# A change to a kernel

A Trainium2 kernel in raw Bass. Each change is traced through the code before it is run; then its result is given, and at the end why.

## The inputs

The reference program's inputs, by name, type and shape:

~~~text
x: float32 [2, 1024, 256]
ctx_1024: float32 [2, 77, 256]
mask_BxS2_bf1: bool [2, 77]
mask_Bx1x1xS2_ik0: int32 [2, 1, 1, 77]
L0_attn_Wq: float32 [256, 256]
L0_attn_Wk: float32 [256, 256]
L0_attn_Wv: float32 [256, 256]
L0_attn_Wo: float32 [256, 256]
L0_attn_W_down_kv: float32 [256, 64]
L0_attn_W_up_k: float32 [64, 256]
L0_attn_W_up_v: float32 [64, 256]
L0_xattn_Wq: float32 [256, 256]
L0_xattn_bq: float32 [256]
L0_xattn_Wk: float32 [256, 256]
L0_xattn_bk: float32 [256]
L0_xattn_Wv: float32 [256, 256]
L0_xattn_bv: float32 [256]
L0_xattn_Wo: float32 [256, 256]
L0_xattn_bo: float32 [256]
L0_ffn_w1: float32 [1024, 256]
L0_ffn_b1: float32 [1024]
L0_ffn_w2: float32 [256, 1024]
L0_ffn_b2: float32 [256]
L1_attn_Wq: float32 [256, 256]
L1_attn_bq: float32 [256]
L1_attn_Wk: float32 [256, 256]
L1_attn_bk: float32 [256]
L1_attn_Wv: float32 [256, 256]
L1_attn_bv: float32 [256]
L1_attn_Wo: float32 [256, 256]
L1_attn_bo: float32 [256]
L1_attn_random_matrix: float32 [16, 64]
L1_xattn_Wq: float32 [256, 256]
L1_xattn_bq: float32 [256]
L1_xattn_Wk: float32 [256, 256]
L1_xattn_bk: float32 [256]
L1_xattn_Wv: float32 [256, 256]
L1_xattn_bv: float32 [256]
L1_xattn_Wo: float32 [256, 256]
L1_xattn_bo: float32 [256]
L1_ffn_Wg: float32 [256, 8]
L1_ffn_bg: float32 [8]
L1_ffn_W1: float32 [8, 256, 1024]
L1_ffn_b1: float32 [8, 1024]
L1_ffn_W2: float32 [8, 1024, 256]
L1_ffn_b2: float32 [8, 256]
~~~

## The kernel

This version passes the check below. Parts that the changes do not touch are left out, as marked.

~~~python
from contextlib import ExitStack
import numpy as np
import concourse.bass as bass
from concourse import mybir
F32 = mybir.dt.float32
BF16 = mybir.dt.bfloat16
U32 = mybir.dt.uint32
I32 = mybir.dt.int32
ALU = mybir.AluOpType
ACT = mybir.ActivationFunctionType
AX = mybir.AxisListType.X
P = 128
B, S, D, H = 2, 1024, 256, 16
HD = D // H
T = B * S
KD = D // P
HP = P // HD
NT = T // P
TPG = 4
NG = NT // TPG
G = TPG * P
# ... lines 22 to 26 left out
M = 64
E = 8
SLOT_TILES = 2 * NT + E - 1
# ... lines 30 to 34 left out
def wait(eng, sem, value):
    if isinstance(value, int) and value <= 0:
        return
    eng.wait_ge(sem, value)
class Steps:
    def __init__(self, eng, sem, start=0):
        self.eng, self.sem, self.n = eng, sem, start
    def did(self, ins):
        ins.then_inc(self.sem, 1)
        self.n += 1
    def wait(self):
        self.eng.wait_ge(self.sem, self.n)
# ... lines 47 to 50 left out
    def sb(self, ctx, name, shape, dt=F32):
        return ctx.enter_context(self.nc.sbuf_tensor(f"{name}_sb", list(shape), dt))
# ... lines 53 to 65 left out
class Incoming:
    def __init__(self, nc, name, copies):
        self.done, self.copies, self.started = nc.alloc_semaphore(name=name), copies, False
    def start(self, eng):
        if not self.started:
            for dst, src in self.copies:
                eng.dma_start(dst, src).then_inc(self.done, 16)
        self.started = True
    def wait(self, eng):
        eng.wait_ge(self.done, 16 * len(self.copies))
# ... lines 76 to 78 left out
def load_tokens(k, d, ahead):
# ... lines 80 to 82 left out
    with nc.Block() as block:
        @block.sync
        def _(sp):
# ... lines 86 to 90 left out
            sp.dma_start(k.hmask[:, :], d["c_hmask"]).then_inc(small_in, 16)
# ... lines 92 to 101 left out
def normalise(k, loads, keep=None, arriving=(), ahead=()):
# ... lines 103 to 107 left out
    with ExitStack() as c, nc.Block() as block:
# ... lines 109 to 156 left out
        def _(act):
            act.wait_ge(var_ready, 1)
            act.activation(std[:, :], var[:, :], ACT.Sqrt).then_inc(std_ready, 1)
            for g in range(NG):
                act.wait_ge(turned, g + 1)
                for kd in range(KD):
                    act.activation(k.xt[:, kd, g * G:(g + 1) * G], k.ps[:, 2 * (g % 2) + kd, :],
# ... lines 164 to 175 left out
def project_out(k, w, bias, attn, ahead=()):
# ... lines 177 to 180 left out
    out_ready, added = k.sem("out_ready"), k.sem("added")
    with ExitStack() as c, nc.Block() as block:
        sid = k.block
        at = k.sb(c, f"at{sid}", [P, KD, 2, G])
# ... lines 185 to 198 left out
        def _(pe):
# ... lines 200 to 207 left out
            for g in range(NG):
                if g + 1 < NG:
                    turn(g + 1)
                for j in range(TPG):
# ... lines 212 to 214 left out
                    wait(pe, added, t - TPG + 1)
# ... lines 216 to 227 left out
        def _(dve):
            for t in range(NT):
# ... lines 230 to 232 left out
                dve.tensor_tensor(k.x[:, t, :], k.x[:, t, :], k.ps[:, 4 + t % TPG, 0:D], ALU.add).then_inc(added, 1)
                if t > 0:
                    dve.wait_ge(added, t)
                    dve.bn_stats(k.stats[:, t - 1, :], k.x[:, t - 1, :])
            dve.wait_ge(added, NT)
            dve.bn_stats(k.stats[:, NT - 1, :], k.x[:, NT - 1, :])
        k.stats_known = True
def project_normalise(k, bias, attn, loads, ahead=(), arrived=()):
# ... lines 241 to 244 left out
    out_ready, added, measured = k.sem("out_ready"), k.sem("added"), k.sem("measured")
# ... lines 246 to 252 left out
    with ExitStack() as c, nc.Block() as block:
        sid = k.block
        at = k.sb(c, f"at{sid}", [P, KD, 2, G])
# ... lines 256 to 278 left out
        def _(pe):
# ... lines 280 to 288 left out
            def turn_normalised(g):
                if g < 2:
                    pe.wait_ge(at_done, KD * (3 + g))
                else:
                    pe.wait_ge(added, NT)
# ... lines 294 to 306 left out
            for g in range(NG):
                if g + 1 < NG:
                    turn(g + 1)
                for j in range(TPG):
# ... lines 311 to 313 left out
                    wait(pe, added, t - TPG + 1)
# ... lines 315 to 321 left out
        def _(act):
# ... lines 323 to 332 left out
            def copy_turned(g):
                act.wait_ge(xn_turned, g + 1)
                for kd in range(KD):
                    act.activation(k.xt[:, kd, g * G:(g + 1) * G], k.ps[:, turned_bank(g, kd), :], ACT.Copy).then_inc(xt_done, 1)
# ... lines 337 to 352 left out
        def _(dve):
            own = Steps(dve, dve_own)
            def add(t):
# ... lines 356 to 358 left out
                dve.tensor_tensor(k.x[:, t, :], k.x[:, t, :], k.ps[:, 4 + t % TPG, 0:D], ALU.add).then_inc(added, 1)
            def measure(t):
                dve.wait_ge(added, t + 1)
# ... lines 362 to 405 left out
def latent_projections(k, v_heads, fade, fade_in, stacks, later):
# ... lines 407 to 414 left out
    SLOTS = PART_SLOTS
# ... lines 416 to 423 left out
    with ExitStack() as c, nc.Block() as block:
        wsum = k.sb(c, "wsum", [P, KD, D])
        wkv = k.sb(c, "wkv", [P, KD, L])
        lat = k.sb(c, "lat", [L, T])
        rest = k.sb(c, "rest", [P, 4, G])
# ... lines 429 to 433 left out
        def _(pe):
# ... lines 435 to 442 left out
            def latent(g):
                wait(pe, lat_done, g)
                for kd in range(KD):
                    last = pe.matmul(k.ps[0:L, 4, :], wkv[:, kd, :], k.xt[:, kd, g * G:(g + 1) * G],
# ... lines 447 to 453 left out
            for g in range(NG):
                rows = slice(g * G, (g + 1) * G)
                for m in range(KD):
# ... lines 457 to 460 left out
                    for kd in range(KD):
                        last = pe.matmul(k.ps[:, m, :], k.w["L0_attn_Wq"][:, kd, m * P:(m + 1) * P],
                                         k.xt[:, kd, rows], start=kd == 0, stop=kd == KD - 1)
# ... lines 464 to 468 left out
                for m in range(KD):
                    n = 4 * g + 2 + m
                    wait(pe, faded, 2 * (n - 3))
                    pe.matmul(k.ps[:, 2 + m, :], k.wuk[:, m * P:(m + 1) * P], lat[:, rows],
# ... lines 473 to 483 left out
        def _(dve):
            own = Steps(dve, bound_own)
            dve.tensor_tensor(wsum[:, :, :], k.w["wk_t"][:, :, :], k.w["wv_t"][:, :, :], ALU.add).then_inc(wsum_ready, 1)
            def apply_fade(e):
# ... lines 488 to 494 left out
                dve.tensor_tensor_reduce(out=rest[:, e % 4, :], in0=k.ps[:, n % 4, :], in1=fade[:, side, half * G:(half + 1) * G],
# ... lines 496 to 519 left out
            own.did(dve.tensor_reduce(side_max[:, :], k.ps[0:1, 7, 0:2 * P].rearrange("p (a n) -> p a n", a=2), AX, ALU.max))
# ... lines 521 to 539 left out
        def _(act):
            def copy_latent(g):
                act.wait_ge(lat_ready, g + 1)
                act.activation(lat[:, g * G:(g + 1) * G], k.ps[0:L, 4, :], ACT.Copy).then_inc(lat_done, 1)
# ... lines 544 to 569 left out
        def _(sp):
            for e in range(NV):
# ... lines 572 to 575 left out
                scratch = stacks.q_scratch if s < 2 else stacks.k_scratch
                sp.wait_ge(part3_done, e + 1)
                rows = slice(b * D + m * P, b * D + (m + 1) * P)
                sp.dma_start(scratch[version, :, half, rows, :].rearrange("c p n -> p c n") if s < 2 else
                             scratch[version, :, rows, half * G:(half + 1) * G].rearrange("c p n -> p c n"),
# ... lines 581 to 588 left out
HEADS = 4
# ... lines 590 to 592 left out
def parts_stored(eng, stacks, count):
    for x in range(PART_SLOTS):
        eng.wait_ge(stacks.stored[x], 16 * len(range(x, count, PART_SLOTS)))
def load_stacks(eng, stacks, g, piece):
    n, half = divmod(g, 2)
    b, first = divmod(n * HEADS, H)
    rows = slice(b * D + first * HD, b * D + (first + HEADS) * HD)
    q_part, k_part = [(0, 0), (0, 1), (0, 2), (1, 0), (1, 1), (2, 0)][piece]
    dst = slice(piece, 6 * HD, 6)
    if half == 0:
        eng.dma_start(stacks.k[dst, n % 2, :, :, :].rearrange("p v h n -> p v (h n)"),
                      stacks.k_scratch[:, k_part, rows, :].rearrange("v (p h) n -> p v (h n)", h=HEADS)
                      ).then_inc(stacks.arrived[g % 3], 16)
    eng.dma_start(stacks.q[dst, g % 3, :, :, :].rearrange("p v h n -> p v (h n)"),
                  stacks.q_scratch[:, q_part, half, rows, :].rearrange("v (p h) n -> p v (h n)", h=HEADS)
                  ).then_inc(stacks.arrived[g % 3], 16)
def stacks_arrived(eng, stacks, g):
    eng.wait_ge(stacks.arrived[g % 3], 16 * sum(6 if x % 2 else 12 for x in range(g % 3, g + 1, 3)))
def latent_attention(k, v_heads, attn, decay, inner, stacks):
# ... lines 612 to 624 left out
    PARTS = 3
# ... lines 626 to 656 left out
    with ExitStack() as c, nc.Block() as block:
# ... lines 658 to 663 left out
        probs = k.sb(c, "probs", [P, HEADS, G])
        probs_d = k.sb(c, "probs_d", [P, 2, HEADS, P])
        mix = k.sb(c, "mix", [P, 2, G])
# ... lines 667 to 694 left out
        def _(pe):
            def scores(tile):
# ... lines 697 to 702 left out
                for version in range(2):
                    for half in range(2):
                        lo, hi = max(half * G, 0 if version == 0 else edge), min((half + 1) * G, edge if version == 0 else S)
                        if lo < hi:
                            last = pe.matmul(k.ps[:, 2 * (tile % 2) + half, lo - half * G:hi - half * G],
# ... lines 708 to 715 left out
            def key_scores(g, i, h):
# ... lines 717 to 720 left out
                edge = min(max(block_of(g, i) * P, 0), G)
                if edge > 0:
                    last = key_product(g, i, h, bank_of(item), 1, 0, edge, 0)
                if edge < G:
                    last = key_product(g, i, h, bank_of(item), 0, edge, G, edge)
# ... lines 726 to 789 left out
        def _(pool):
            own = Steps(pool, split_own)
            def stage_values(n):
                b, first = divmod(n * HEADS, H)
                wait(pool, summed, (n - 1) * 2 * QT)
                pool.tensor_copy(vh[:, n % 2, :, :, 0:HD], v_heads[:, b * H + first:b * H + first + HEADS, :, :]).then_inc(v_staged, 1)
# ... lines 796 to 829 left out
        def _(dve):
            def weight(g):
                b, first = divmod(g // 2 * HEADS, H)
# ... lines 833 to 837 left out
                dve.tensor_tensor(attn[:, t:t + TPG, first * HD:(first + HEADS) * HD].rearrange("p j (h d) -> p j h d", d=HD),
                                  o[:, :, :, 0:HD], inv[:, g % 2, :, :].unsqueeze(3).to_broadcast([P, TPG, HEADS, HD]),
                                  ALU.mult).then_inc(weighted, 1)
            def window(tile):
                g, x = divmod(tile, TILES)
                off = (QT - 1 - g % 2 * TPG - x % TPG) * P
                return slice(off, off + S)
# ... lines 845 to 869 left out
            def clipped_path():
                own = Steps(dve, clip_own)
                def clipped_highest(tile):
# ... lines 873 to 884 left out
                    dve.tensor_reduce(peak[:, g % 2, x:x + 1], junk[:, 0, :], AX, ALU.max).then_inc(peaked, 1)
# ... lines 886 to 895 left out
                def clip_unit(g, i, h):
# ... lines 897 to 900 left out
                    if h < HEADS:
                        fall, top = decay[:, off:off + G], wide[:, h, :, :].rearrange("p j n -> p (j n)")
                        low, high = junk[:, 0, 0:G], junk[:, 0, G:2 * G]
                    else:
# ... lines 905 to 908 left out
                        low, high = [junk[:, 0, y * G:(y + 1) * G].rearrange("p (h n) -> p h n", h=HEADS) for y in range(2)]
# ... lines 910 to 968 left out
    o.tiles = [k.sb(c, f"ctx{sid}", [P, KD, B * C]), k.sb(c, f"bq{sid}", [P, KD]), k.sb(c, f"bk{sid}", [P, KD]),
               k.sb(c, f"bv{sid}", [C, D]), k.sb(c, f"mask{sid}", [P, B * C], mask.dtype), k.sb(c, f"fill{sid}", [P, P]),
               k.sb(c, f"keymask{sid}", [C, B], mask.dtype)]
# ... lines 972 to 976 left out
def cross_attention(k, attn, wq, wk, wv, operands, later, ternary=None):
    nc = k.nc
    k.next_block()
    own_sem = k.sem("own")
# ... lines 981 to 989 left out
    PAIR = 2
    SLOTS = KD * PAIR
    UNITS = NG * SLOTS
    VW = 32
    PARTS = 3
# ... lines 995 to 999 left out
    with ExitStack() as c, nc.Block() as block:
# ... lines 1001 to 1007 left out
        parity = k.sb(c, f"parity{sid}", [P, PAIR])
# ... lines 1009 to 1012 left out
        kb = k.sb(c, f"kb{sid}", [P, PAIR, KD, B * C])
        va = k.sb(c, f"va{sid}", [C, B, H, VW])
        qt = k.sb(c, f"qt{sid}", [P, KD, T])
# ... lines 1016 to 1018 left out
        peak_t = k.sb(c, f"peakt{sid}", [P, T], BF16)
        pt = k.sb(c, f"pt{sid}", [C, 2, RG, G])
        inv = k.sb(c, f"inv{sid}", [P, 2, H])
        mix = k.sb(c, f"mix{sid}", [P, 2, SLOTS, G])
# ... lines 1023 to 1039 left out
        def _(pe):
# ... lines 1041 to 1049 left out
            def project(n):
# ... lines 1051 to 1054 left out
                for kd in range(KD):
                    last = pe.matmul(k.ps[:, q_bank(n), :], wq[:, kd, m * P:(m + 1) * P],
                                     k.xt[:, kd, g * G:(g + 1) * G], start=kd == 0, stop=kd == KD - 1)
                last.then_inc(q_ready, 1)
            def scores(t, half):
# ... lines 1060 to 1068 left out
                for kd in range(KD):
                    for r in range(2 * half, 2 * half + 2):
                        rows = slice(32 * r, 32 * r + 32)
                        last = pe.matmul(k.ps[:, 2 * set_of(t, half) + r % 2, kd * PAIR * C:(kd + 1) * PAIR * C],
                                         qt[rows, kd, t * P:(t + 1) * P], kb[rows, :, kd, b * C:(b + 1) * C],
# ... lines 1074 to 1084 left out
            def key_scores(n):
                g, s = divmod(n, SLOTS)
                b, (kd, j) = g * TPG // QT, divmod(s, PAIR)
                tokens = slice(g * G, (g + 1) * G)
# ... lines 1089 to 1091 left out
                for r in range(RG):
                    rows = slice(32 * r, 32 * r + 32)
                    pe.matmul(k.ps[0:C, r, :], kb[rows, j, kd, b * C:(b + 1) * C], qt[rows, kd, tokens],
# ... lines 1095 to 1097 left out
                for r in range(RG):
                    rows = slice(32 * r, 32 * r + PARTS * SLOTS)
                    last = pe.matmul(k.ps[0:C, r, :], minus_one[rows, s, :], peak_t[rows, tokens],
# ... lines 1101 to 1103 left out
            def mix_values(n):
                g, s = divmod(n, SLOTS)
                b, (kd, j) = g * TPG // QT, divmod(s, PAIR)
# ... lines 1107 to 1110 left out
                for r in range(RG):
                    last = pe.matmul(k.ps[VW * r:VW * (r + 1), 6, :], va[:, b, kd * HP + PAIR * r + j, :], pt[:, n % 2, r, :],
                                     start=True, stop=True)
                last.then_inc(mixed, 1)
            def turn_mix(t):
# ... lines 1116 to 1121 left out
                for s in range(SLOTS):
                    kd, j = divmod(s, PAIR)
                    heads = k.ps[:, turn_bank(t), :].rearrange("p (a r j x) -> p a r j x", a=KD, r=RG, j=PAIR)[:, kd, :, j, :]
# ... lines 1125 to 1193 left out
        def _(dve):
# ... lines 1195 to 1199 left out
            own.did(dve.tensor_reduce(parity[:, :], k.hmask[:, :].rearrange("p (a j) -> p j a", j=PAIR), AX, ALU.add))
# ... lines 1201 to 1218 left out
            for j in range(PAIR):
# ... lines 1220 to 1225 left out
            def highest(t, half):
# ... lines 1227 to 1233 left out
                dve.tensor_reduce(peak[:, t % TPG, 2 * half:2 * half + 2, :],
                                  k.ps[:, bank:bank + 2, 0:SLOTS * C].rearrange("p r (s n) -> p r s n", n=C),
                                  AX, ALU.max).then_inc(peaked, 1)
# ... lines 1237 to 1261 left out
        def _(act):
            def copy_q(n):
                g, m = divmod(n, KD)
                act.wait_ge(q_ready, n + 1)
                act.activation(qt[:, m, g * G:(g + 1) * G], k.ps[:, q_bank(n), :], ACT.Identity,
                               bias=bq_sb[:, m:m + 1]).then_inc(q_done, 1)
            def copy_peaks(g):
                act.wait_ge(peaks_turned, g + 1)
                act.activation(peak_t[:, g * G:(g + 1) * G], k.ps[:, 7, :], ACT.Copy).then_inc(peaks_copied, 1)
# ... lines 1271 to 1305 left out
def ternary_ffn(k, w1q, w2q, winv, b1, b2):
# ... lines 1307 to 1315 left out
    hq_ready, h_turned, hqt_done, down_ready, added = (
        k.sem("hq_ready"), k.sem("h_turned"), k.sem("hqt_done"), k.sem("down_ready"), k.sem("added"))
    even_h, odd_h = k.sem("even_h"), k.sem("odd_h")
    NF = F // 512
    with ExitStack() as c, nc.Block() as block:
# ... lines 1321 to 1342 left out
        def root(own, out, s, v, r, tmp, raw):
            own.did(own.eng.reciprocal(r, raw))
            own.wait()
            own.did(own.eng.tensor_tensor(tmp, v, r, ALU.mult))
            own.wait()
            own.did(own.eng.tensor_tensor(s, tmp, raw, ALU.add))
            own.wait()
            own.did(own.eng.tensor_scalar(tmp, s, 0.5, None, ALU.mult))
            own.wait()
            own.did(own.eng.reciprocal(out, tmp))
            own.wait()
        def quant_scales(own, peak_, rms_, winv_):
            dve = own.eng
# ... lines 1356 to 1368 left out
        def y_ready(eng, t):
            eng.wait_ge(odd_y if t % 2 else even_y, t // 2 + 1)
        @block.vector
        def _(dve):
# ... lines 1373 to 1392 left out
            for t in range(NT):
                y_ready(dve, t)
                own.did(dve.tensor_reduce(peak[:, t:t + 1], y[:, t, :], AX, ALU.max, apply_absolute_value=True))
            own.wait()
            quant_scales(own, peak, rms, winv[:, 0:1])
            def highest(t):
                dve.wait_ge(gelu_done, t + 1)
                own.did(dve.tensor_reduce(peak2[:, t:t + 1], hh[:, t, :], AX, ALU.max, apply_absolute_value=True))
# ... lines 1401 to 1425 left out
            for t in range(NT):
# ... lines 1427 to 1430 left out
                dve.scalar_tensor_tensor(out=k.x[:, t, :], in0=k.ps[:, 6 + t % 2, 0:D], scalar=xinv[:, t:t + 1],
                                         in1=k.x[:, t, :], op0=ALU.mult, op1=ALU.add).then_inc(added, 1)
# ... lines 1433 to 1494 left out
        def _(pe):
# ... lines 1496 to 1515 left out
            k.spin(pe, 0, 9)
            def turn_h(t):
                pe.wait_ge(hq_ready, t + 1)
                wait(pe, hqt_done, t - 1)
                for f in range(FT):
                    last = pe.transpose(psb[:, 2 + t % 2, f * P:(f + 1) * P], hq[:, t % 2, f * P:(f + 1) * P], identb[:, :])
                last.then_inc(h_turned, 1)
            turn_h(0)
            turn_h(1)
            for t in range(NT):
                pe.wait_ge(hqt_done, t + 1)
                wait(pe, added, t - 1)
                for f in range(FT):
                    last = pe.matmul(k.ps[:, 6 + t % 2, 0:D], hqt[:, t % 2, f, :], w2q[:, f, :],
                                     start=f == 0, stop=f == FT - 1)
                last.then_inc(down_ready, 1)
                if t + 2 < NT:
                    turn_h(t + 2)
    k.stats_known = False
def feature_operands(k, c, d):
    room = [k.sb(c, "l_bq", [P, KD]), k.sb(c, "l_bk", [P, KD]), k.sb(c, "l_bv", [P, D]), k.sb(c, "l_r8", [P, M])]
    loads = [(room[0][:, :], d["L1_attn_bq"]), (room[1][:, :], d["L1_attn_bk"]),
             (room[2][:, :], d["L1_attn_bv"].partition_broadcast(P))]
    return room, loads + [(room[3][h * HD:(h + 1) * HD, :], d["L1_attn_random_matrix"]) for h in range(HP)]
def feature_attention(k, attn, wq, wk, wv, operands):
    nc = k.nc
    k.next_block()
    own_sem, operands_done = k.sem("own"), k.sem("operands_done")
    proj_ready, proj_done = k.sem("proj_ready"), k.sem("proj_done")
    v_ready, v_done = k.sem("v_ready"), k.sem("v_done")
    x_ready, negated, exp_done, feat_done = (
        k.sem("x_ready"), k.sem("negated"), k.sem("exp_done"), k.sem("feat_done"))
    kv_used, kv_copied, kv_turned, kv_done = k.sem("kv_used"), k.sem("kv_copied"), k.sem("kv_turned"), k.sem("kv_done")
    mixed, mix_copied, mix_turned = k.sem("mixed"), k.sem("mix_copied"), k.sem("mix_turned")
    floored, inverted, weighted = k.sem("floored"), k.sem("inverted"), k.sem("weighted")
    VW = 32
    RG = 4
    PAIR = 2
    FLOOR = 1e-6 * 256.0
    KU = NT
    QU = NG * TPG
    LATE = TPG + 3
    TAIL_BANKS = [7, 0, 2, 4]
    with ExitStack() as c, nc.Block() as block:
        bq_sb, bk_sb, bv_sb, r8 = operands
        mask4 = k.sb(c, "l_mask4", [P, 4])
        parity = k.sb(c, "l_parity", [P, PAIR])
        rbd4 = k.sb(c, "l_rbd4", [P, 4, M])
        rbd2 = k.sb(c, "l_rbd2", [P, PAIR, M])
        pj = k.sb(c, "l_pj", [P, 2, KD, G])
        va = k.sb(c, "l_va", [P, NT, H, VW])
        low = k.sb(c, "l_low", [P, 3, 2 * 512])
        kp = k.sb(c, "l_kp", [P, 3, 2, KD, 4, M])
        qp = k.sb(c, "l_qp", [P, 2, KD, RG, G])
        kvt = k.sb(c, "l_kvt", [P, B, KD, PAIR * M])
        kv = k.sb(c, "l_kv", [P, B, KD, RG, PAIR * VW])
        mix = k.sb(c, "l_mix", [P, 2, TPG, G])
        den = k.sb(c, "l_den", [P, 2, H])
        inv = k.sb(c, "l_inv", [P, 2, H])
        def turn_bank(t):
            return TAIL_BANKS[t % TPG] if t >= NT - TPG else 7
        @block.tensor
        def _(pe):
            def project(n, w):
                g, m = divmod(n % (KD * NG), KD)
                wait(pe, proj_done, n - 1)
                for kd in range(KD):
                    last = pe.matmul(k.ps[:, 4 + m, :], w[:, kd, m * P:(m + 1) * P],
                                     k.xt[:, kd, g * G:(g + 1) * G], start=kd == 0, stop=kd == KD - 1)
                last.then_inc(proj_ready, 1)
            def values(t):
                wait(pe, v_done, t)
                for kd in range(KD):
                    last = pe.matmul(k.ps[:, 6, 0:D], k.xt[:, kd, t * P:(t + 1) * P], wv[:, kd, :],
                                     start=kd == 0, stop=kd == KD - 1)
                last.then_inc(v_ready, 1)
            def key_features(t):
                g, j = divmod(t, TPG)
                if j == 0:
                    pe.wait_ge(proj_done, KD * (g + 1))
                wait(pe, feat_done, t - 1)
                for kd in range(KD):
                    for a in range(2):
                        rows = slice(64 * a, 64 * a + 64)
                        last = pe.matmul(k.ps[:, 2 * (t % 2) + a, kd * 4 * M:(kd + 1) * 4 * M],
                                         pj[rows, g % 2, kd, j * P:(j + 1) * P],
                                         rbd4[rows, :, :].rearrange("p h m -> p (h m)"), start=True, stop=True)
                last.then_inc(x_ready, 1)
            def key_value(t):
                b, q = divmod(t, QT)
                pe.wait_ge(feat_done, t + 1)
                pe.wait_ge(v_done, t + 1)
                if q == 0:
                    wait(pe, kv_copied, b)
                for kd in range(KD):
                    for j in range(PAIR):
                        s = kd * PAIR + j
                        for r in range(RG):
                            last = pe.matmul(k.ps[VW * r:VW * (r + 1), 7, s * M:(s + 1) * M],
                                             va[:, t, kd * HP + PAIR * r + j, :], kp[:, t % 3, r // 2, kd, 2 * (r % 2) + j, :],
                                             start=q == 0 and s == 0, stop=q == QT - 1, skip_group_check=True)
                last.then_inc(kv_used, 1)
            for m in range(KD):
                project(m, wk)
            pe.wait_ge(operands_done, 1)
            for t in range(NT):
                g, j = divmod(t, TPG)
                key_features(t)
                values(t)
                if 1 <= j <= KD:
                    n = KD * (g + 1) + j - 1
                    project(n, wk if g + 1 < NG else wq)
                if t > 1:
                    key_value(t - 2)
            def query_features(n):
                g, u = divmod(n - KU, TPG)
                kd, half = divmod(u, 2)
                if u == 0:
                    pe.wait_ge(proj_done, KD * (NG + g + 1))
                wait(pe, feat_done, n - 1)
                for r in range(2 * half, 2 * half + 2):
                    rows = slice(32 * r, 32 * r + 32)
                    last = pe.matmul(k.ps[:, 2 * (n % 2) + r % 2, :], rbd2[rows, :, :].rearrange("p h m -> p (h m)"),
                                     pj[rows, g % 2, kd, :], start=True, stop=True)
                last.then_inc(x_ready, 1)
            def mix_values(n):
                g, u = divmod(n - KU, TPG)
                b, (kd, half) = g * TPG // QT, divmod(u, 2)
                pe.wait_ge(feat_done, n + 1)
                wait(pe, mix_copied, n - KU)
                if n == KU:
# ... lines 1647 to 1672 left out
                            last = pe.transpose(k.ps[:, 6, (b * KD + kd) * P:(b * KD + kd + 1) * P], kvt[:, b, kd, :], k.ident[:, :])
                    last.then_inc(kv_turned, 1)
                if 2 <= i < QU + 2:
                    mix_values(n - 2)
                if i >= LATE:
                    if i >= QU + 2:
                        pe.wait_ge(proj_done, 2 * KD * NG)
                        k.spin(pe, 5, 3)
                    turn_mix(i - LATE)
        @block.scalar
        def _(act):
            def copy_proj(n):
                g, m = divmod(n, KD)
                act.wait_ge(proj_ready, n + 1)
                wait(act, x_ready, TPG * (g - 1))
                bias = bk_sb if g < NG else bq_sb
                act.activation(pj[:, g % 2, m, :], k.ps[:, 4 + m, :], ACT.Identity, bias=bias[:, m:m + 1]).then_inc(proj_done, 1)
            def exponential(n):
                act.wait_ge(x_ready, n + 1)
                wait(act, feat_done, n - 2)
                act.activation(low[:, n % 3, :], k.ps[:, 2 * (n % 2):2 * (n % 2) + 2, :].rearrange("p a n -> p (a n)"),
                               ACT.Relu, scale=-1.0).then_inc(negated, 1)
                act.wait_ge(negated, n + 1)
                act.activation(low[:, n % 3, :], low[:, n % 3, :], ACT.Exp, scale=-1.0).then_inc(exp_done, 1)
            def copy_mix(n):
                g, u = divmod(n - KU, TPG)
                act.wait_ge(mixed, n - KU + 1)
                wait(act, mix_turned, TPG * (g - 1))
                act.activation(mix[:, g % 2, u, :], k.ps[:, 6, :], ACT.Copy).then_inc(mix_copied, 1)
            for m in range(KD):
                copy_proj(m)
            for n in range(KU + QU + 2):
                if n < KU + QU:
                    g, j = divmod(n, TPG)
                    exponential(n)
                    if n < KU and 1 <= j <= KD:
                        copy_proj(KD * (g + 1) + j - 1)
                    elif n >= KU and j < KD and g + 1 < 2 * NG:
                        copy_proj(KD * (g + 1) + j)
                if n >= KU + 2:
                    copy_mix(n - 2)
        @block.vector
        def _(dve):
            own = Steps(dve, own_sem)
            own.did(dve.tensor_reduce(mask4[:, :], k.hmask[:, :].rearrange("p (a h) -> p h a", a=2), AX, ALU.add))
            own.did(dve.tensor_reduce(parity[:, :], k.hmask[:, :].rearrange("p (a j) -> p j a", j=PAIR), AX, ALU.add))
            own.wait()
            for h in range(4):
                own.did(dve.tensor_scalar(rbd4[:, h, :], r8[:, :], mask4[:, h:h + 1], None, ALU.mult))
            for j in range(PAIR):
                own.did(dve.tensor_scalar(rbd2[:, j, :], r8[:, :], parity[:, j:j + 1], None, ALU.mult))
            own.wait()
            dve.memset(kv[:, :, :, :, :], 0.0).then_inc(operands_done, 1)
            own.did(dve.memset(va[:, :, :, HD + 1:VW], 0.0))
            own.did(dve.memset(va[:, :, :, HD:HD + 1], 1.0))
            def unit(n):
                return k.ps[:, 2 * (n % 2):2 * (n % 2) + 2, :].rearrange("p a n -> p (a n)")
            def feature(n):
                dve.wait_ge(exp_done, n + 1)
                if n < KU:
                    wait(dve, kv_used, n - 2)
                    dst = kp[:, n % 3, :, :, :, :].rearrange("p a k h m -> p (a k h m)")
                else:
                    g, u = divmod(n - KU, TPG)
                    kd, half = divmod(u, 2)
                    wait(dve, mixed, TPG * (g - 1))
                    dst = qp[:, g % 2, kd, 2 * half:2 * half + 2, :].rearrange("p r n -> p (r n)")
                dve.scalar_tensor_tensor(out=dst, in0=unit(n), scalar=0.0, in1=low[:, n % 3, :],
                                         op0=ALU.max, op1=ALU.add).then_inc(feat_done, 1)
            def copy_v(t):
                dve.wait_ge(v_ready, t + 1)
                dve.tensor_tensor(va[:, t, :, 0:HD], k.ps[:, 6, 0:D].rearrange("p (h d) -> p h d", d=HD),
                                  bv_sb[:, :].rearrange("p (h d) -> p h d", d=HD), ALU.add).then_inc(v_done, 1)
            def copy_kv(b):
                dve.wait_ge(kv_used, QT * (b + 1))
                dve.tensor_copy(kvt[:, b, :, :].rearrange("p k n -> p (k n)"), k.ps[:, 7, 0:2 * P]).then_inc(kv_copied, 1)
            def spread_kv():
                dve.wait_ge(kv_turned, 1)
                src = k.ps[:, 6, :].rearrange("p (b k r n) -> p b k r n", b=B, k=KD, n=VW)
                own.did(dve.tensor_copy(kv[0:64, :, :, :, 0:VW].rearrange("p b k r n -> p (b k r) n"),
                                        src[0:64].rearrange("p b k r n -> p (b k r) n")))
                own.did(dve.tensor_copy(kv[64:P, :, :, :, VW:2 * VW].rearrange("p b k r n -> p (b k r) n"),
                                        src[64:P].rearrange("p b k r n -> p (b k r) n")))
                own.wait()
                dve.nop(nofuse=True).then_inc(kv_done, 1)
            def weight(t):
                dve.wait_ge(mix_turned, t + 1)
                o = k.ps[:, turn_bank(t), :].rearrange("p (h d) -> p h d", d=VW)
                dve.tensor_scalar(den[:, t % 2, :], o[:, :, HD], FLOOR, None, ALU.max).then_inc(floored, 1)
                dve.wait_ge(floored, t + 1)
                dve.reciprocal(inv[:, t % 2, :], den[:, t % 2, :]).then_inc(inverted, 1)
                dve.wait_ge(inverted, t + 1)
                dve.tensor_tensor(attn[:, t, 0:D].rearrange("p (h d) -> p h d", d=HD), o[:, :, 0:HD],
# ... lines 1766 to 1782 left out
def route(k, r, xn, scratch):
    nc = k.nc
    k.next_block()
    own_sem, gated, logits_copied, logits_turned = k.sem("own"), k.sem("gated"), k.sem("logits_copied"), k.sem("logits_turned")
# ... lines 1787 to 1793 left out
    CODE = SLOT_TILES
    GATES = 32
    with ExitStack() as c, nc.Block() as block:
        gates = k.xt[:, 0, 0:G]
# ... lines 1798 to 1804 left out
        at = k.sb(c, "at_f", [P, NT, 8])
# ... lines 1806 to 1823 left out
        hot_tile = rest[:, 0:N * SLOT_TILES].rearrange("p (n s) -> p n s", n=N)
        marks = rest[:, N * SLOT_TILES:3 * N * SLOT_TILES].rearrange("p (n v s) -> p n v s", n=N, v=2)
        source = k.sb(c, "source", [P, SLOT_TILES])
        second = k.sb(c, "second", [P, SLOT_TILES])
        token = k.sb(c, "token_f", [P, SLOT_TILES])
        owned = k.sb(c, "owned", [P, SLOT_TILES, E])
        tile_owned = k.sb(c, "tile_owned", [P, SLOT_TILES])
        owner = k.sb(c, "owner", [1, SLOT_TILES])
# ... lines 1832 to 1834 left out
        def _(sp):
            for g in range(NG):
                sp.dma_start(scratch.x[g * G:(g + 1) * G, :].rearrange("(t p) n -> p t n", p=P),
# ... lines 1838 to 1843 left out
        def _(pool):
# ... lines 1845 to 1854 left out
            pool.tensor_tensor(marks[:, :, 0, :], hot_tile[:, :, :],
                               codes[:, :].unsqueeze(2).to_broadcast([P, N, SLOT_TILES]), ALU.mult).then_inc(marks_done, 1)
        @block.tensor
        def _(pe):
            r.small_in.wait(pe)
            for kd in range(KD):
                for g in range(NG):
                    last = pe.matmul(k.ps[GATES * g:GATES * (g + 1), 0, :], r.wg[:, kd, :], k.xt[:, kd, g * G:(g + 1) * G],
# ... lines 1863 to 1879 left out
            for n in range(N):
                pe.wait_ge(hot_lanes, n + 1)
                last = pe.matmul(k.ps[:, 2, 0:2 * SLOT_TILES], hot_lane[:, n, :], marks[:, n, :, :].rearrange("p v s -> p (v s)"),
# ... lines 1883 to 1895 left out
        def _(dve):
# ... lines 1897 to 1905 left out
            step(dve.tensor_reduce(m1[:, :], logit[:, :, :], AX, ALU.max))
            dve.tensor_tensor(logit[:, :, :], logit[:, :, :], wide(m1[:, :]), ALU.subtract).then_inc(exp_ready, 1)
            dve.wait_ge(exp_done, 1)
            step(dve.tensor_reduce(ssum[:, :], prob[:, :, :], AX, ALU.add))
# ... lines 1910 to 1936 left out
            step(dve.tensor_reduce(firsts[:, 0, 5:5 + E], over[:, :, :], AX, ALU.add))
# ... lines 1938 to 1940 left out
            first = firsts[:, 3, 4:4 + E]
            step(dve.scalar_tensor_tensor(out=place[:, :, :], in0=first.unsqueeze(1).to_broadcast([P, NT, E]), scalar=float(P),
# ... lines 1943 to 1946 left out
            step(dve.tensor_reduce(slot[:, :], weighed[:, :, :, :].rearrange("p n t e -> p (n t) e"), AX, ALU.add))
# ... lines 1948 to 1952 left out
            dve.tensor_tensor(hot_tile[:, :, :], starts[:, 0:SLOT_TILES].unsqueeze(1).to_broadcast([P, N, SLOT_TILES]),
                              start[:, :].unsqueeze(2).to_broadcast([P, N, SLOT_TILES]), ALU.is_equal).then_inc(hot_tiles, 1)
# ... lines 1955 to 1957 left out
            step(dve.tensor_copy(second[:, :], k.ps[:, 2, SLOT_TILES:2 * SLOT_TILES]))
            step(dve.scalar_tensor_tensor(out=source[:, :], in0=k.ps[:, 2, 0:SLOT_TILES], scalar=float(P),
                                          in1=second[:, :], op0=ALU.mult, op1=ALU.add))
            step(dve.tensor_scalar(second[:, :], source[:, :], float(CODE * P + T), float(T), ALU.is_ge, ALU.mult))
            step(dve.tensor_tensor(token[:, :], source[:, :], second[:, :], ALU.subtract))
            own.did(dve.tensor_scalar(r.token[:, :], token[:, :], -float(CODE * P), 0.0, ALU.add, ALU.max))
            own.did(dve.tensor_tensor(r.row[:, :], source[:, :], r.idle[:, :], ALU.max))
            step(dve.tensor_tensor(owned[:, :, :], r.iota[:, 0:SLOT_TILES].unsqueeze(2).to_broadcast([P, SLOT_TILES, E]),
                                   first.unsqueeze(1).to_broadcast([P, SLOT_TILES, E]), ALU.is_ge))
            step(dve.tensor_reduce(tile_owned[:, :], owned[:, :, :], AX, ALU.add))
            step(dve.tensor_scalar(owner[:, :], tile_owned[0:1, :], -1.0, None, ALU.add))
            own.did(dve.tensor_copy(r.owner[:, :], owner[:, :]))
def experts(k, r, scratch, spare, out):
    nc = k.nc
    k.next_block()
    x_in = [k.sem(f"x_in{u}") for u in range(2)]
    y_out = [k.sem(f"y_out{u}") for u in range(2)]
    x_turned, x_copied, chosen, bias_taken = k.sem("x_turned"), k.sem("x_copied"), k.sem("chosen"), k.sem("bias_taken")
    y_in = [k.sem(f"y_in{u}") for u in range(TPG)]
    added, stored, table_own, weight_own = k.sem("added"), k.sem("stored"), k.sem("table_own"), k.sem("weight_own")
    pre_ready, h_done = k.sem("pre_ready"), k.sem("h_done")
    y_ready, y_copied = k.sem("y_ready"), k.sem("y_copied")
    BODY = 2
    NB = (SLOT_TILES - 1) // BODY
    HALF = FT // 2
    with ExitStack() as c, nc.Block() as block:
        w1 = spare[:, :, :].rearrange("p t n -> p (t n)").rearrange("p (u k n) -> p u k n", u=2, k=KD)
        b1 = k.sb(c, "tile_b1", [P, 2, FT])
        b2 = k.sb(c, "tile_b2", [P, 2, D])
        xs = k.sb(c, "slots_x", [P, 2, D])
        xst = k.sb(c, "slots_xt", [P, 2, KD, P])
        ys = k.sb(c, "slots_y", [P, 2, D])
        ht = k.xt[:, 0, :].rearrange("p (u f n) -> p u f n", u=2, f=FT)
        def bodies(eng, step):
            for s in range(BODY):
                step(0, s)
            with eng.Fori(1, NB - 1) as i:
                for s in range(BODY):
                    step(i, s)
            for s in range(BODY):
                step(NB - 1, s)
            step(NB, 0)
        def exists(i, s):
            return not isinstance(i, int) or i * BODY + s < SLOT_TILES
        rows = k.xt[:, :, :].rearrange("p k n -> p (k n)").rearrange("p (u t n) -> p u t n", u=TPG, n=D)
        @block.sync
        def _(sp):
            for u in range(2):
                sp.wait_ge(y_out[u], (NB + (u == 0)) * 16)
            for n in range(2 * NG):
                g, choice = divmod(n, 2)
                wait(sp, added, (n - TPG + 1) * TPG)
                first = SLOT_TILES * P + choice * T + g * G
                sp.dma_start(rows[:, n % TPG, :, :], scratch.y[first:first + G, :].rearrange("(t p) n -> p t n", p=P)
                             ).then_inc(y_in[n % TPG], 16)
        @block.tensor
        def _(pe):
            def turn_x(i, s):
                n = i * BODY + s
                u = s % 2
                pe.wait_ge(x_in[u], (i + s // BODY + 1) * 16)
                wait(pe, x_copied, n)
                for kd in range(KD):
                    last = pe.transpose(k.ps[:, 7, (u * KD + kd) * P:(u * KD + kd + 1) * P],
                                        xs[:, u, kd * P:(kd + 1) * P], k.ident[:, :])
                last.then_inc(x_turned, 1)
            def up(i, s):
                n = i * BODY + s
                u = s % 2
                pe.wait_ge(x_copied, n + 1)
                pe.wait_ge(chosen, 2 * n + 2)
                for f in range(FT):
                    if f % HALF == 0:
                        wait(pe, h_done, 2 * (n - 2) + f // HALF + 1)
                    for kd in range(KD):
                        last = pe.matmul(k.ps[:, 2 * u + f // HALF, (f % HALF) * P:(f % HALF + 1) * P],
                                         w1[:, u, kd, f * P:(f + 1) * P], xst[:, u, kd, :], start=kd == 0, stop=kd == KD - 1)
                    if f % HALF == HALF - 1:
                        last.then_inc(pre_ready, 1)
            def down(i, s):
                n = i * BODY + s
                pe.wait_ge(h_done, 2 * n + 2)
                wait(pe, y_copied, n)
                pe.nop(nofuse=True)
                e = pe.value_load(r.owner[0:1, bass.ds(n, 1)], min_val=0, max_val=E - 1)
                for f in range(FT):
                    last = pe.matmul(k.ps[:, 6, s * D:(s + 1) * D], ht[:, s, f, :],
                                     r.w2[:, bass.ds(e, 1), f, :].rearrange("p a n -> p (a n)"), start=f == 0, stop=f == FT - 1)
                last.then_inc(y_ready, 1)
            def step(i, s):
                if exists(i, s + 1):
                    up(i, s + 1)
                if exists(i, s + 2):
                    turn_x(i, s + 2)
                down(i, s)
            k.spin(pe, 0, 8)
            turn_x(0, 0)
            turn_x(0, 1)
            up(0, 0)
            bodies(pe, step)
        @block.gpsimd
        def _(pool):
            def gather(n):
                if n < SLOT_TILES:
                    wait(pool, x_turned, n - 1)
                    pool.indirect_dma_start(out=xs[:, n % 2, :], out_offset=None, in_=scratch.x[:, :],
                                            in_offset=bass.IndirectOffsetOnAxis(ap=r.token[:, n:n + 1], axis=0)
                                            ).then_inc(x_in[n % 2], 16)
            for n in range(4):
                gather(n)
            for n in range(SLOT_TILES):
                gather(n + 4)
                pool.wait_ge(y_copied, n + 1)
                pool.indirect_dma_start(out=scratch.y[:, :], out_offset=bass.IndirectOffsetOnAxis(ap=r.row[:, n:n + 1], axis=0),
                                        in_=ys[:, n % 2, :], in_offset=None).then_inc(y_out[n % 2], 16)
        @block.scalar
        def _(act):
            def copy_x(i, s):
                n = i * BODY + s
                u = s % 2
                act.wait_ge(x_turned, n + 1)
                wait(act, pre_ready, 2 * (n - 1))
                act.activation(xst[:, u, :, :].rearrange("p k n -> p (k n)"), k.ps[:, 7, u * D:(u + 1) * D],
                               ACT.Copy).then_inc(x_copied, 1)
            def hidden(i, s):
                n = i * BODY + s
                act.wait_ge(chosen, 2 * n + 2)
                wait(act, y_ready, n - 1)
                for f in range(FT):
                    if f % HALF == 0:
                        act.wait_ge(pre_ready, 2 * n + f // HALF + 1)
                    ins = act.activation(ht[:, s, f, :], k.ps[:, 2 * s + f // HALF, (f % HALF) * P:(f % HALF + 1) * P],
                                         ACT.Gelu_apprx_tanh, bias=b1[:, s, f:f + 1])
                    if f % HALF == HALF - 1:
                        ins.then_inc(h_done, 1)
            def step(i, s):
                hidden(i, s)
                if exists(i, s + 2):
                    copy_x(i, s + 2)
            act.activation(r.warm[:, :], k.ident[0:1, 0:1], ACT.Gelu_apprx_tanh).then_inc(table_own, 1)
            copy_x(0, 0)
            copy_x(0, 1)
            bodies(act, step)
            for g in range(NG):
                act.wait_ge(added, 2 * TPG * (g + 1))
                b, q = divmod(g * TPG, QT)
                act.dma_start(out[b, q * P:(q + TPG) * P, :].rearrange("(t p) n -> p t n", p=P),
                              k.x[:, g * TPG:(g + 1) * TPG, :]).then_inc(stored, 16)
            act.wait_ge(stored, NG * 16)
        @block.vector
        def _(dve):
            def choose(i, s):
                n = i * BODY + s
                u = s % 2
                wait(dve, pre_ready, 2 * (n - 1))
                wait(dve, h_done, 2 * (n - 1))
                dve.nop(nofuse=True)
                e = dve.value_load(r.owner[0:1, bass.ds(n, 1)], min_val=0, max_val=E - 1)
                dve.tensor_copy(w1[:, u, :, :].rearrange("p k n -> p (k n)"),
                                r.w1[:, bass.ds(e, 1), :, :].rearrange("p a k n -> p (a k n)")).then_inc(chosen, 1)
                dve.tensor_copy(b1[:, u, :], r.b1[:, bass.ds(e, 1), :].rearrange("p a n -> p (a n)")).then_inc(chosen, 1)
                return e
            def take_bias(s, e):
                dve.tensor_copy(b2[:, s % 2, :], r.b2[:, bass.ds(e, 1), :].rearrange("p a n -> p (a n)")).then_inc(bias_taken, 1)
            def step(i, s):
                n = i * BODY + s
                if exists(i, s + 2):
                    e = choose(i, s + 2)
                dve.wait_ge(y_ready, n + 1)
                dve.wait_ge(bias_taken, n + 1)
                if not (isinstance(i, int) and i == 0):
                    dve.wait_ge(y_out[s], i * 16)
                dve.tensor_tensor(ys[:, s, :], k.ps[:, 6, s * D:(s + 1) * D], b2[:, s, :], ALU.add).then_inc(y_copied, 1)
                if exists(i, s + 2):
                    wait(dve, y_copied, n + 1)
                    take_bias(s, e)
            for s in range(2):
                take_bias(s, choose(0, s))
            own = Steps(dve, weight_own)
            own.did(dve.tensor_tensor(r.sum[:, :], r.best[:, :, 0], r.best[:, :, 1], ALU.add))
            own.wait()
            own.did(dve.tensor_scalar(r.sum[:, :], r.sum[:, :], 1e-8, None, ALU.add))
            own.wait()
            own.did(dve.reciprocal(r.sum[:, :], r.sum[:, :]))
            own.wait()
            for choice in range(2):
                own.did(dve.tensor_tensor(r.weight[:, choice, :], r.best[:, :, choice], r.sum[:, :], ALU.mult))
            own.wait()
            bodies(dve, step)
            for n in range(2 * NG):
                g, choice = divmod(n, 2)
                dve.wait_ge(y_in[n % TPG], 16 * (n // TPG + 1))
                wait(dve, added, n * TPG)
                for j in range(TPG):
                    t = g * TPG + j
                    dve.scalar_tensor_tensor(out=k.x[:, t, :], in0=rows[:, n % TPG, j, :], scalar=r.weight[:, choice, t:t + 1],
                                             in1=k.x[:, t, :], op0=ALU.mult, op1=ALU.add).then_inc(added, 1)
# ... lines 2155 to 2166 left out
def program(nc, d, out):
    with ExitStack() as ctx:
        k = Core(nc)
        k.x = k.sb(ctx, "x", [P, NT, D])
        k.xt = k.sb(ctx, "xt", [P, KD, T])
# ... lines 2172 to 2176 left out
        k.hmask = k.sb(ctx, "hmask", [P, HP])
        k.ps = ctx.enter_context(nc.psum_tensor("banks", [P, 8, 512], F32))
        k.stats, k.stats_known = k.sb(ctx, "stats", [P, NT, 6]), False
        with ExitStack() as c:
            stacks = Stacks()
            stacks.q_scratch = nc.dram_tensor("q_parts", (2, 3, 2, B * D, G), BF16).ap()
            stacks.k_scratch = nc.dram_tensor("k_parts", (2, 3, B * D, S), BF16).ap()
            stacks.q = k.sb(c, "q_stack", [P, 3, 2, HEADS, G], BF16)
            stacks.k = k.sb(c, "k_stack", [P, 2, 2, HEADS, S], BF16)
            stacks.arrived = [nc.alloc_semaphore(name=f"stacks{slot}") for slot in range(3)]
            stacks.stored = [nc.alloc_semaphore(name=f"stored{x}") for x in range(PART_SLOTS)]
            stacks.parts = k.sb(c, "parts", [P, PART_SLOTS, 3, G], BF16)
# ... lines 2189 to 2235 left out
        with ExitStack() as c:
# ... lines 2237 to 2240 left out
            r.token = k.sb(c, "token", [P, SLOT_TILES], U32)
            r.row = k.sb(c, "output_row", [P, SLOT_TILES], U32)
# ... lines 2243 to 2245 left out
            r.owner = k.sb(c, "tile_owner", [1, SLOT_TILES], I32)
# ... lines 2247 to 2252 left out
            r.before = k.sb(c, "before", [P, P])
            r.idle = k.sb(c, "idle_rows", [P, SLOT_TILES])
# ... lines 2255 to 2269 left out
            scratch = Slots()
            scratch.x = nc.dram_tensor("tokens_x", (T, D), F32).ap()
            scratch.y = nc.dram_tensor("outputs_y", (SLOT_TILES * P + 2 * T, D), F32).ap()
            route(k, r, attn, scratch)
            experts(k, r, scratch, attn, out)
COLUMNS = ["L0_xattn_bq", "L0_xattn_bk", "L1_attn_bq", "L1_attn_bk", "L1_xattn_bq", "L1_xattn_bk", "L1_ffn_b1"]
def split3(v):
    rows = []
    for _ in range(3):
        m, e = np.frexp(v)
        part = np.trunc(m * 256.0) / 256.0 * 2.0 ** e
        rows.append(part)
# ... lines 2282 to 2284 left out
    out[:, 0:3, :] = np.array(rows, np.float32)[None, :, None]
    return out.reshape(P, P)
def layout(inputs):
# ... lines 2288 to 2293 left out
    a["c_ctx_t"] = np.ascontiguousarray(np.asarray(inputs["ctx_1024"]).reshape(B * C, D).T)
    a["c_mask0"] = np.ascontiguousarray(inputs["mask_BxS2_bf1"]).view(np.uint8).reshape(B * C)
    a["c_mask1"] = np.ascontiguousarray(inputs["mask_Bx1x1xS2_ik0"]).reshape(B * C)
    for n in ("0", "1"):
        a["c_keymask" + n] = np.ascontiguousarray(a["c_mask" + n].reshape(B, C).T)
# ... lines 2299 to 2302 left out
    a["c_idle"] = np.ascontiguousarray(np.arange(SLOT_TILES * P, dtype=np.float32).reshape(SLOT_TILES, P).T)
# ... lines 2304 to 2328 left out
~~~

## The check

Each version is built for the chip and then run in the instruction-level simulator with its race detector on. The run must end, and the outputs must be finite and agree with the reference within bounds. A version can fail by a data race, a semaphore race, a deadlock, NaN or inf, wrong values, a read of memory that it has not written, or a refusal by the build. The simulator fills memory that was never written with NaN and refuses most reads of bytes that still belong to an earlier tile. The race detector takes semaphore waits and drains, with what follows from them, as order. Queue order serves between TensorE's matmuls and transposes, except in the row-tile case below; on another engine it does not order a compute instruction's write after an earlier compute instruction's read, whatever the distance. It also counts as data races, when nothing orders them, two engines on one PSUM bank and 32-partition quadrant, reads included; two matmuls from different row tiles of one tiling mode into one bank and quadrant; and two Pool instructions in which different Q7 cores both read or both write the same 16 partitions, the cores being counted from each operand's start partition. A wait on an engine's compute instruction covers its earlier compute instructions. Most reads of SBUF or PSUM bytes last written under another tensor's name are refused, padding included.

## Change 1, to the kernel above

~~~diff
--- before.py
+++ after.py
@@ -1558,9 +1558,7 @@
     TAIL_BANKS = [7, 0, 2, 4]
     with ExitStack() as c, nc.Block() as block:
         bq_sb, bk_sb, bv_sb, r8 = operands
-        mask4 = k.sb(c, "l_mask4", [P, 4])
         parity = k.sb(c, "l_parity", [P, PAIR])
-        rbd4 = k.sb(c, "l_rbd4", [P, 4, M])
         rbd2 = k.sb(c, "l_rbd2", [P, PAIR, M])
         pj = k.sb(c, "l_pj", [P, 2, KD, G])
         va = k.sb(c, "l_va", [P, NT, H, VW])
@@ -1595,11 +1593,12 @@
                     pe.wait_ge(proj_done, KD * (g + 1))
                 wait(pe, feat_done, t - 1)
                 for kd in range(KD):
-                    for a in range(2):
-                        rows = slice(64 * a, 64 * a + 64)
-                        last = pe.matmul(k.ps[:, 2 * (t % 2) + a, kd * 4 * M:(kd + 1) * 4 * M],
+                    for r in (0, 2, 1, 3):
+                        rows = slice(32 * r, 32 * r + 32)
+                        first = kd * 4 * M + r % 2 * PAIR * M
+                        last = pe.matmul(k.ps[:, 2 * (t % 2) + r // 2, first:first + PAIR * M],
                                          pj[rows, g % 2, kd, j * P:(j + 1) * P],
-                                         rbd4[rows, :, :].rearrange("p h m -> p (h m)"), start=True, stop=True)
+                                         rbd2[rows, :, :].rearrange("p h m -> p (h m)"), start=True, stop=True)
                 last.then_inc(x_ready, 1)
             def key_value(t):
                 b, q = divmod(t, QT)
@@ -1714,11 +1713,8 @@
         @block.vector
         def _(dve):
             own = Steps(dve, own_sem)
-            own.did(dve.tensor_reduce(mask4[:, :], k.hmask[:, :].rearrange("p (a h) -> p h a", a=2), AX, ALU.add))
             own.did(dve.tensor_reduce(parity[:, :], k.hmask[:, :].rearrange("p (a j) -> p j a", j=PAIR), AX, ALU.add))
             own.wait()
-            for h in range(4):
-                own.did(dve.tensor_scalar(rbd4[:, h, :], r8[:, :], mask4[:, h:h + 1], None, ALU.mult))
             for j in range(PAIR):
                 own.did(dve.tensor_scalar(rbd2[:, j, :], r8[:, :], parity[:, j:j + 1], None, ALU.mult))
             own.wait()
~~~

### Trace

1. The diff, hunk by hunk.
   - Hunk 1 removes SBUF tensors `mask4` and `rbd4`; `parity` and `rbd2` stay.
   - Hunk 2 changes `key_features`. The 64-row loop over `a` becomes a loop over `r in (0, 2, 1, 3)` with 32-row slices, columns `first:first + PAIR * M`, bank `2 * (t % 2) + r // 2`, and moving operand `rbd2`. The semaphore `x_ready` still gets one increment per call.
   - Hunk 3 removes the `mask4` reduction and the four `rbd4` products on the Vector engine, with their `own` increments.

2. Hunk 1, names. In the printed lines `mask4` was read only by the removed products, and `rbd4` only by the replaced matmul. Lines 1647 to 1672 and 1766 to 1782 are left out, so any use there cannot be read. SBUF use falls by 16 + 1024 bytes per partition, so space is not in question. `rbd2[rows, :, :]` is [32, 2, 64], or 128 moving columns after the rearrange. The stationary operand `pj[rows, g % 2, kd, j * P:(j + 1) * P]` is [32, 128]. Both start at partition 32r with r in 0..3, a legal row tile, and the output is 128 fp32 columns inside one bank. These shapes are legal.

3. Hunk 3, counting. Does removing increments unbalance a wait? `Steps.did` adds one to `n` for each increment, and `Steps.wait` waits for that `n`. Now one reduction gives `own_sem` 1 and the wait asks for 1; two products bring it to 3 and the wait asks for 3. Then `dve.memset(kv...)` increments `operands_done`. The Tensor queue passes `pe.wait_ge(operands_done, 1)` before the first `key_features(0)`. Both `rbd2` products therefore finish, through `own.wait()`, before the first new read. The bytes are written under the name `rbd2` over all 128 partitions. This closes.

4. Hunk 2, values. M = 64, PAIR = 2, KD = 2. Is each head's result placed where it was?
   - The old matmul for half `a` wrote four 64-column heads starting at `kd * 256`, head h of the half at `kd * 256 + h * 64`.
   - The new one for r = 0, kd = 0 writes columns 0:128 of bank offset 0. For r = 1 it writes 128:256 of offset 0, for r = 2 columns 0:128 of offset 1, and for r = 3 columns 128:256 of offset 1. With kd = 1 these become 256:384 and 384:512.
   - A 32-row group holds two 16-row heads. `parity` keeps the first for j = 0 and the second for j = 1, so columns hold head 2 * (r % 2) + j of half r // 2. That is the index `2 * (r % 2) + j` with `r // 2` which `key_value` reads from `kp`.
   The other rows contributed zeros in the old form, so the intended values match.

5. Hunk 2, start flags. Four matmuls per bank per unit use `start=True`. The second clears written-bits of the whole bank over all four quadrants. Does that lose data? The Trainium skill's PSUM page states that only the bits are cleared and bytes not written keep their data. No group here accumulates across instructions, because each is `start=True, stop=True` on disjoint columns. Accumulation is not harmed.

6. Hunk 2, reader order. t = 0: banks 0 and 1, and `wait(pe, feat_done, -1)` is skipped. t = 1: banks 2 and 3, and the wait is for 0, also skipped. t = 2: banks 0 and 1 again, waiting `feat_done` ≥ 1, so the Vector read of unit 0 has ended. That read itself followed `exp_done` ≥ 1, so the Scalar read of `ps` for unit 0 is also over. t = 7: banks 2 and 3, waiting for 6, which covers unit 5. t = 15: banks 2 and 3, waiting for 14, which covers unit 13. Between units the banks are handed over properly.

7. Hunk 2, order inside one unit. Which matmuls share a bank, and from which row tiles? For t = 0, in issue order:
   - kd 0, r 0: row tile 0, bank 0, columns 0:128.
   - kd 0, r 2: row tile 64, bank 1, columns 0:128.
   - kd 0, r 1: row tile 32, bank 0, columns 128:256.
   - kd 0, r 3: row tile 96, bank 1, columns 128:256.
   - kd 1, r 0: row tile 0, bank 0, columns 256:384.
   - kd 1, r 2: row tile 64, bank 1, columns 256:384.
   - kd 1, r 1: row tile 32, bank 0, columns 384:512.
   - kd 1, r 3: row tile 96, bank 1, columns 384:512.
   Every output has 128 partitions, so each touches all four quadrants. Row tiles 0 and 32 both write bank 0, and 64 and 96 both write bank 1, all in the 32-row mode.

8. Does anything order row tile 0's write of bank 0 before row tile 32's? The loop body is a bare `pe.matmul`; the only increment is `last.then_inc(x_ready, 1)` after both loops, and the only waits precede them. The order (0, 2, 1, 3) merely inserts one matmul on another bank, which is issue order and not a wait. Queue order is excepted across row tiles. The Trainium skill's PSUM page says that different row tiles may not access one bank at once, that software must synchronise them, and that two such writes into one bank and quadrant raise the collision at four or more fp32 columns. Here there are 128. Disjoint columns do not help, since the hazard is per bank and quadrant.

9. Could the old form have had the same hazard? There `a` = 0 wrote only bank offset 0 from row tile 0, and `a` = 1 only offset 1 from row tile 64, so each bank had one row tile within a unit. `query_features` likewise uses `r % 2` over two consecutive row tiles, one bank each. Its later unit on the same banks, with another pair of tiles, waits for `feat_done` of the earlier one. The new mapping by `r // 2` puts two row tiles in one bank with no such wait.

10. Remaining neighbours. `values(t)` uses bank 6, `project` banks 4 and 5, and `key_value` bank 7, none of which is a feature bank. At the switch to `query_features(16)` the wait is `feat_done` ≥ 15, which covers unit 14 on banks 0 and 1. The count of `x_ready` is still one per unit, so `exponential` and `copy_proj` see the values they had. No deadlock or semaphore fault follows.

11. Weighing. Values, semaphores, initial writes and operand shapes all close. The one fault is step 8: in `key_features(0)` the r = 0 and r = 1 matmuls write bank 0, all quadrants, from different row tiles with nothing ordering them, and the same happens for r = 2 and r = 3 in bank 1. It is present in every key unit on every schedule. The forecast is a data race of the PSUM bank kind, met at the first key-feature unit.

Verdict before the run: it fails with a data race (chance of passing: 4 in 100).

### Result

The version failed with a data race.

~~~text
PsumBankConflict: PSUM bank conflict (core 0): PE WRITE(banks) and the earlier PE WRITE(banks) both use PSUM bank 0, partitions 0-31, and nothing orders them: the earlier instruction is PE instruction #3785 and engine PE is only synchronized with PE instructions through #3784. PSUM collision: two Tensor Engine matmuls from different row tiles (stationary operands at SBUF partitions 0 and 32, tiling mode 32x128) write the same PSUM bank quadrant (partitions 0-127 and 0-127) without ordering. The PE array runs different row tiles of one tiling mode concurrently; on trn2 this is NRT error 1004 (PSUM_COLLISION) at 4 or more fp32 columns per matmul and silently wrong sums at 1-2 columns.
Prior Instruction I-20819 :  PE Matmult wait:S[b10_proj_done]>=2 out=[dt.float32@banks_set:[[4096, 128], [1, 128]]] in=[dt.float32@l_rbd2_sb_set:[[128, 32], [1, 128]], dt.float32@l_pj_sb_set:[[2048, 32], [1, 128]]] start_tensor_calc=True stop_tensor_calc=True tile_size=(32, 128) tile_position=(0, 0) 
Current Instruction I-20821 :  PE Matmult out=[dt.float32@banks_set+128:[[4096, 128], [1, 128]]] in=[dt.float32@l_rbd2_sb_set+4096:[[128, 32], [1, 128]], dt.float32@l_pj_sb_set+65536:[[2048, 32], [1, 128]]] start_tensor_calc=True stop_tensor_calc=True tile_size=(32, 128) tile_position=(32, 0) 
~~~

## Trying a fix

Step 8 found it: the message's bank 0 pair, at `tile_position` (0, 0) and (32, 0), is r = 0 and r = 1 of `key_features(0)`, with PE synchronised only through #3784. Four row tiles share two banks, so a completion wait or an explicit drain must separate the tile pairs; reordering cannot.

~~~diff
--- before.py
+++ after.py
@@ -1541,4 +1541,5 @@
     nc = k.nc
     k.next_block()
+    tiles_done = k.sem("tiles_done")
     own_sem, operands_done = k.sem("own"), k.sem("operands_done")
     proj_ready, proj_done = k.sem("proj_ready"), k.sem("proj_done")
@@ -1593,11 +1594,16 @@
                     pe.wait_ge(proj_done, KD * (g + 1))
                 wait(pe, feat_done, t - 1)
-                for kd in range(KD):
-                    for r in (0, 2, 1, 3):
-                        rows = slice(32 * r, 32 * r + 32)
-                        first = kd * 4 * M + r % 2 * PAIR * M
-                        last = pe.matmul(k.ps[:, 2 * (t % 2) + r // 2, first:first + PAIR * M],
-                                         pj[rows, g % 2, kd, j * P:(j + 1) * P],
-                                         rbd2[rows, :, :].rearrange("p h m -> p (h m)"), start=True, stop=True)
+                for odd in range(2):
+                    if odd == 1:
+                        pe.wait_ge(tiles_done, t + 1)
+                    for kd in range(KD):
+                        for r in (odd, odd + 2):
+                            rows = slice(32 * r, 32 * r + 32)
+                            first = kd * 4 * M + r % 2 * PAIR * M
+                            last = pe.matmul(k.ps[:, 2 * (t % 2) + r // 2, first:first + PAIR * M],
+                                             pj[rows, g % 2, kd, j * P:(j + 1) * P],
+                                             rbd2[rows, :, :].rearrange("p h m -> p (h m)"), start=True, stop=True)
+                    if odd == 0:
+                        last.then_inc(tiles_done, 1)
                 last.then_inc(x_ready, 1)
             def key_value(t):
~~~

Tiles 0 and 64 write separate banks; their fourth matmul raises `tiles_done` to t + 1, and its wait covers all four before tiles 32 and 96 start. The increment precedes its wait in the queue, so no deadlock arises, and `x_ready` stays at one per unit. Columns are unchanged. The remaining risk is one more semaphore in the block, whose allocator is left out; that weighs little. Chance of passing: 91 in 100.

The patched version passed the check.

The pass confirms that one completion wait between the tile pairs cures the race, with outputs within bounds, though the patched version was not run on a chip. The extra semaphore also fitted. `mask4` and `rbd4` stay removed, so the whole change is kept. What is given up is overlap of row tiles 0 and 64 with 32 and 96 inside a key unit. No other printed place needs mending.

## Why change 1 failed

The deciding rule is in the check, the message and the Trainium skill's PSUM page: matmuls from different row tiles of one tiling mode into one bank and quadrant need synchronisation, and neither disjoint columns nor issue order supplies it. Before the change, the two 64-row tiles of a key unit each had a bank of their own.

The fault is one of the chip too: the message gives NRT error 1004 at four or more fp32 columns, and here there are 128. Not run on a chip.

The trace in hindsight. The forecast was right, by the true cause. Steps 7 and 8 decided it.

Step 9 is false where it says of `query_features` "Its later unit on the same banks, with another pair of tiles". Both the bank pair and `half` follow the parity of n, since KU = 16 and TPG = 4 are even. Units 16 and 18 both use banks 0 and 1 with r = 0 and 1, the same pair of tiles.

Step 2 left open uses of the removed tensors in unprinted lines. The patched version keeps them removed and passes, so none was needed. It also keeps the bank and column mapping of step 4, whose value match the failing run never reached; its outputs agree with the reference within bounds.

To carry over. When a matmul is split into smaller row tiles, list bank, quadrants and row tile for every matmul in issue order, and check that no two row tiles of one tiling mode write the same bank and quadrant without a completion wait or an explicit drain that orders them, even on disjoint columns or with another matmul in between.
